# Re-slotted per-group schedule of the attention stages across the PE, ACT, Pool and DVE streams in the fused cross-attention and MoE kernel

A Trainium2 kernel in raw Bass, reviewed for correctness before it was run.

## The reference

~~~python
import numpy as np
import jax
import jax.numpy as jnp
def _softmax(x, axis=-1):
    return jax.nn.softmax(x, axis=axis)
def _gelu(x):
    return jax.nn.gelu(x, approximate=True)
def _silu(x):
    return jax.nn.silu(x)
def _sigmoid(x):
    return jax.nn.sigmoid(x)
def _layernorm(x, axis=-1, eps=1e-05):
    m = jnp.mean(x, axis=axis, keepdims=True)
    v = jnp.var(x, axis=axis, keepdims=True)
    return (x - m) / jnp.sqrt(v + eps)
def _scatter_add(tgt, idx, src, axis=0):
    return tgt.at[idx].add(src)
def _segment_sum(src, seg, n):
    return jax.ops.segment_sum(src, seg, n)
kernel_name = 'mk_xattn_ffn_d1_seqx_r8_8c0a59'
def setup_inputs(seed: int=0):
    np.random.seed(seed)
    _w = jnp.asarray
    def _rec_inputs():
        import jax
        import jax.numpy as jnp
        _rk = jax.random.key(seed)
        x = 2.818e-05 + 1 * jax.random.normal(jax.random.fold_in(_rk, 1), (32, 64, 128), jnp.float32)
        _lenS = 64 - jax.random.randint(jax.random.fold_in(_rk, 7), (32,), 0, max(1, 64 // 4) + 1, jnp.int32)
        _lenS2 = 64 - jax.random.randint(jax.random.fold_in(_rk, 8), (32,), 0, max(1, 64 // 4) + 1, jnp.int32)
        _ctx_1024P = jax.random.normal(jax.random.fold_in(_rk, 11), (32, 16, 128), jnp.float32)
        _ctx_1024c = jax.random.dirichlet(jax.random.fold_in(_rk, 511), 0.3 * jnp.ones((16,), jnp.float32), (32, 64))
        _ctx_1024t = jnp.einsum('bsk,bkd->bsd', _ctx_1024c, _ctx_1024P)
        _ctx_1024t = _ctx_1024t * jax.lax.rsqrt(jnp.mean(jnp.square(_ctx_1024t)) + 1e-12) * 0.953939
        ctx_1024 = -0.000392918 + 0.999932 * (_ctx_1024t + 0.3 * jax.random.normal(jax.random.fold_in(_rk, 611), (32, 64, 128), jnp.float32))
        return (x, ctx_1024)
    x, ctx_1024 = _rec_inputs()
    def _L0_xattn_setup():
        import jax, jax.numpy as jnp
        import numpy as np
        B, L, D = (8, 256, 128)
        key = jax.random.key(seed)
        k1, k2, k3 = jax.random.split(key, 3)
        enc_outputs = jax.random.normal(k1, (B, L, D), dtype=jnp.float32)
        x = jax.random.normal(k2, (B, L, D), dtype=jnp.float32)
        Wq = jax.random.normal(k3, (D, D), dtype=jnp.float32) * (1.0 / np.sqrt(D))
        return {'enc_outputs': enc_outputs, 'x': x, 'Wq': Wq}
    _L0_xattn_all = _L0_xattn_setup()
    _L0_xattn_in = {k: v for k, v in _L0_xattn_all.items() if k in ('Wq',)}
    del _L0_xattn_all
    def _L0_ffn_setup():
        import jax, jax.numpy as jnp
        import numpy as np
        TOP_K = 2
        N_EXPERTS = 8
        key = jax.random.key(seed)
        k_x, k_g, k_w1, k_w2 = jax.random.split(key, 4)
        B, S, d_in, d_hid, d_out, E = (8, 256, 128, 256, 128, N_EXPERTS)
        s_gate = float(np.sqrt(6.0 / (d_in + E)))
        s_w1 = float(np.sqrt(6.0 / (d_in + d_hid)))
        s_w2 = float(np.sqrt(6.0 / (d_hid + d_out)))
        x = jax.random.normal(k_x, (B, S, d_in), dtype=jnp.float32)
        gate_W = jax.random.uniform(k_g, (d_in, E), jnp.float32, -s_gate, s_gate)
        W1 = jax.random.uniform(k_w1, (E, d_in, d_hid), jnp.float32, -s_w1, s_w1)
        b1 = jnp.zeros((E, d_hid), jnp.float32)
        W2 = jax.random.uniform(k_w2, (E, d_hid, d_out), jnp.float32, -s_w2, s_w2)
        b2 = jnp.zeros((E, d_out), jnp.float32)
        return {'x': x, 'gate_W': gate_W, 'W1': W1, 'b1': b1, 'W2': W2, 'b2': b2}
    _L0_ffn_all = _L0_ffn_setup()
    _L0_ffn_in = {k: v for k, v in _L0_ffn_all.items() if k in ('gate_W', 'W1', 'b1', 'W2', 'b2')}
    del _L0_ffn_all
    return {'x': x, 'ctx_1024': ctx_1024, 'L0_xattn_Wq': _L0_xattn_in['Wq'], 'L0_ffn_gate_W': _L0_ffn_in['gate_W'], 'L0_ffn_W1': _L0_ffn_in['W1'], 'L0_ffn_b1': _L0_ffn_in['b1'], 'L0_ffn_W2': _L0_ffn_in['W2'], 'L0_ffn_b2': _L0_ffn_in['b2']}
def reference(x, ctx_1024, L0_xattn_Wq, L0_ffn_gate_W, L0_ffn_W1, L0_ffn_b1, L0_ffn_W2, L0_ffn_b2):
    import jax
    import jax.numpy as jnp
    def _L0_xattn_ref(enc_outputs, x, Wq):
        import jax, jax.numpy as jnp
        import numpy as np
        B, L, D = (8, 256, 128)
        d_k = x.shape[-1]
        q = jnp.einsum('bld,hd->blh', x, Wq)
        k = jnp.einsum('bld,hd->blh', enc_outputs, Wq)
        v = k
        scores = jnp.einsum('bqh,bkh->bqk', q, k) / jnp.sqrt(jnp.float32(d_k))
        Lq, Lk = (scores.shape[1], scores.shape[2])
        causal = jnp.tril(jnp.ones((Lq, Lk), dtype=bool))
        scores = jnp.where(causal, scores, -jnp.inf)
        attn = jax.nn.softmax(scores, axis=-1)
        return jnp.einsum('bqk,bkh->bqh', attn, v)
    def _L0_ffn_ref(x, gate_W, W1, b1, W2, b2):
        import jax, jax.numpy as jnp
        import numpy as np
        TOP_K = 2
        N_EXPERTS = 8
        E = W1.shape[0]
        d_in = x.shape[-1]
        d_out = W2.shape[-1]
        x_flat = x.reshape(-1, d_in)
        logits = x_flat @ gate_W
        gates = jax.nn.softmax(logits, axis=-1)
        tk_g, tk_i = jax.lax.top_k(gates, TOP_K)
        tk_g = tk_g / (jnp.sum(tk_g, axis=-1, keepdims=True) + 1e-08)
        cw = jnp.sum(jax.nn.one_hot(tk_i, E, dtype=x.dtype) * tk_g[..., None], axis=1)
        out = x_flat
        for e in range(E):
            h = jax.nn.relu(x_flat @ W1[e] + b1[e])
            out = out + cw[:, e:e + 1] * (h @ W2[e] + b2[e])
        return out.reshape(x.shape[:-1] + (d_out,))
    x = x + _L0_xattn_ref(ctx_1024, _layernorm(x, axis=-1), L0_xattn_Wq)
    x = x + _L0_ffn_ref(_layernorm(x, axis=-1), L0_ffn_gate_W, L0_ffn_W1, L0_ffn_b1, L0_ffn_W2, L0_ffn_b2)
    return x
_drawn_inputs = setup_inputs
def setup_inputs(seed=0):
    import zlib
    import numpy as np
    out = dict(_drawn_inputs(seed))
    spreads = {'L0_ffn_b1': (0.0, 0.296), 'L0_ffn_b2': (0.0, 0.1)}
    factors = {}
    for name, (base, spread) in spreads.items():
        noise = np.random.default_rng([zlib.crc32(name.encode()), seed]).standard_normal(out[name].shape)
        drawn = base * np.exp(spread * noise) if base else spread * noise
        out[name] = jnp.asarray(drawn.astype(out[name].dtype))
    for name, factor in factors.items():
        out[name] = (out[name] * factor).astype(out[name].dtype)
    return out
~~~

## The kernel before

This version deadlocked:

~~~text
DeadlockException: Deadlock detected!
simulate(): machine quiescent with 8 timeline(s) still parked — deadlock:
  core 0 I-1562: parked on SemWait { wait: SyncWait { sync_type: semaphore, id: 157, ant_name: Some("z_ps"), wait_mode: sem_ge_imm, wait_value: Some(17), wait_reg: None }, receive_overhead_ns: 4 }
  core 0 I-1828: parked on SemWait { wait: SyncWait { sync_type: semaphore, id: 158, ant_name: Some("h_ready"), wait_mode: sem_ge_imm, wait_value: Some(17), wait_reg: None }, receive_overhead_ns: 8 }
  core 0 I-2223: parked on SemWait { wait: SyncWait { sync_type: semaphore, id: 159, ant_name: Some("hhi_ready"), wait_mode: sem_ge_imm, wait_value: Some(17), wait_reg: None }, receive_overhead_ns: 7 }
  core 0 I-2225: parked on DeviceAcquire { device: Engine { engine: DVE, component: WAIT_STAGE }, role: OTHER, parts: DeviceParts { mask: 65535, mode: 0 } }
  core 0 I-2227: parked on DeviceAcquire { device: Engine { engine: DVE, component: WAIT_STAGE }, role: OTHER, parts: DeviceParts { mask: 65535, mode: 0 } }
  core 0 I-2229: parked on DeviceAcquire { device: Engine { engine: DVE, component: WAIT_STAGE }, role: OTHER, parts: DeviceParts { mask: 65535, mode: 0 } }
  core 0 I-452: parked on SemWait { wait: SyncWait { sync_type: semaphore, id: 147, ant_name: Some("xlo_ready"), wait_mode: sem_ge_imm, wait_value: Some(2), wait_reg: None }, receive_overhead_ns: 12 }
[cut]
~~~

~~~python
import concourse.bass as bass
from concourse import mybir
from contextlib import ExitStack
fp32 = mybir.dt.float32
fp16 = mybir.dt.float16
i32 = mybir.dt.int32
ALU = mybir.AluOpType
ACT = mybir.ActivationFunctionType
AX = mybir.AxisListType
class Chain:
    def __init__(self, engine, semaphore, base=0):
        self.engine, self.semaphore, self.base, self.count = engine, semaphore, base, 0
    def mark(self, instruction):
        instruction.then_inc(self.semaphore, 1)
        self.count += 1
    def wait(self):
        self.engine.wait_ge(self.semaphore, self.base + self.count)
    def link(self, instruction):
        self.mark(instruction)
        self.wait()
def xattn_moe(nc, x, ctx, wq, gate_w, w1, b1, w2, b2, out):
    P = 128
    BATCH, SEQ, D = x.shape
    E, _, HID = w1.shape
    TOKENS = BATCH * SEQ
    TILES = TOKENS // P
    TG = 4
    GROUPS = TILES // TG
    GT = TG * P
    C = HID // P
    EPS = 1e-5
    SCALE = float(D) ** -0.5
    MASKED = 1e30
    SX, SW, SH = 16.0, 64.0, 16.0
    HB = 4
    LO_CREDIT, Y_CREDIT, YF_CREDIT = HB, 1, 2
    NB2 = 3 * 32
    x_v = x.rearrange("b s d -> (b s) d").rearrange("(t p) d -> p t d", p=P)
    ctx_v = ctx.rearrange("b s d -> (b s) d").rearrange("(t p) d -> p t d", p=P)
    out_v = out.rearrange("b s d -> (b s) d").rearrange("(t p) d -> p t d", p=P)
    w2_v = w2.rearrange("e (c p) n -> e p c n", p=P)
    stack = ExitStack()
    with stack:
        def sb(name, shape, dt=fp32):
            return stack.enter_context(nc.sbuf_tensor(name, shape, dt))
        def bank(name):
            return stack.enter_context(nc.psum_tensor(name, [P, 512], fp32))
        def sem(name):
            return stack.enter_context(nc.semaphore(name))
        x_sb = sb("x_sb", [P, TILES, D])
        ctx_sb = sb("ctx_sb", [P, TG, D])
        wq_sb = sb("wq_sb", [P, D])
        gate_sb = sb("gate_sb", [P, E])
        b1_rows = sb("b1_rows", [E * C, P])
        b2_rows = sb("b2_rows", [NB2, D])
        w1_sb = sb("w1_sb", [P, E, HID])
        w2_sb = sb("w2_sb", [P, E, C, D])
        ident = sb("ident", [P, P])
        ident16 = sb("ident16", [P, P], fp16)
        mask = sb("mask", [P, P])
        restart = sb("restart", [P, TG, E])
        half = sb("half", [P, TILES])
        gram = sb("gram", [P, D])
        wqT = sb("wqT", [P, D])
        b1T = sb("b1T", [P, E * C])
        w1_hi = sb("w1_hi", [P, E, HID], fp16)
        w1_lo = sb("w1_lo", [P, E, HID], fp16)
        w2_hi = sb("w2_hi", [P, E, C, D], fp16)
        w2_lo = sb("w2_lo", [P, E, C, D], fp16)
        gate_hi = sb("gate_hi", [P, E], fp16)
        gate_lo = sb("gate_lo", [P, E], fp16)
        b2_cat = sb("b2_cat", [NB2, D], fp16)
        stats = sb("stats", [P, TILES, 6])
        mv = sb("mv", [P, TILES, 2])
        rstd = sb("rstd", [P, TILES])
        xn = sb("xn", [P, TG, D])
        xnT = sb("xnT", [P, TG, P])
        ctxT = sb("ctxT", [P, TG, P])
        gT = sb("gT", [P, TG, P])
        neg_s = sb("neg_s", [P, TG, P])
        neg_max = sb("neg_max", [P, TG])
        probs = sb("probs", [P, TG, P])
        row_sum = sb("row_sum", [P, TG])
        inv_sum = sb("inv_sum", [P, TG])
        probsT = sb("probsT", [P, TG, P])
        uT = sb("uT", [P, TG, P])
        x1 = sb("x1", [P, TG, D])
        stats2 = sb("stats2", [P, TG, 6])
        mv2 = sb("mv2", [P, TG, 2])
        var2 = sb("var2", [P, TG])
        rstd2 = sb("rstd2", [P, TG])
        xf = sb("xf", [P, TG, D])
        logits = sb("logits", [P, TG, E])
        top8 = sb("top8", [P, TG, 8])
        below = sb("below", [P, TG, E])
        gate_exp = sb("gate_exp", [P, TG, E])
        is_second = sb("is_second", [P, TG, E])
        nth = sb("nth", [P, TG, E])
        one_above = sb("one_above", [P, TG])
        above = sb("above", [P, TG, E])
        chosen = sb("chosen", [P, TG, E])
        sum_two = sb("sum_two", [P, TG])
        sum_all = sb("sum_all", [P, TG])
        inv_two = sb("inv_two", [P, TG])
        weight = sb("weight", [P, TG, E])
        weight_y = sb("weight_y", [P, TG, E])
        weight_cat = sb("weight_cat", [P, TG, NB2], fp16)
        weight_catT = sb("weight_catT", [NB2, TG, P], fp16)
        x_hi = sb("x_hi", [P, GROUPS, GT], fp16)
        x_lo = sb("x_lo", [P, GROUPS, GT], fp16)
        h = sb("h", [P, HB, GT])
        h_hi = sb("h_hi", [P, HB, GT], fp16)
        h_lo = sb("h_lo", [P, HB, GT], fp16)
        acc = sb("acc", [P, TILES, D])
        psA, psB, psC, psD = (bank(f"ps{c}") for c in "ABCD")
        psH = [bank(f"psH{i}") for i in range(2)]
        psY = [bank(f"psY{i}") for i in range(2)]
        wq_in, small_in = sem("wq_in"), sem("small_in")
        x_in, ctx_in = [sem("x_in0"), sem("x_in_rest")], sem("ctx_in")
        w_in = [sem(f"w_in{e}") for e in range(E)]
        out_done = sem("out_done")
        const_zero, const_ready = sem("const_zero"), sem("const_ready")
        prep_ps, gram_ready, wqT_ready = sem("prep_ps"), sem("gram_ready"), sem("wqT_ready")
        b1_ready, small_hi, small_lo = sem("b1_ready"), sem("small_hi"), sem("small_lo")
        whi_ready, wlo_ready = sem("whi_ready"), sem("wlo_ready")
        var_ready, rstd_ready, xn_ready = sem("var_ready"), sem("rstd_ready"), sem("xn_ready")
        xnT_ps, xnT_ready, ctxT_ps, ctxT_ready = sem("xnT_ps"), sem("xnT_ready"), sem("ctxT_ps"), sem("ctxT_ready")
        gT_ps, gT_ready, scores_ps, neg_ready = sem("gT_ps"), sem("gT_ready"), sem("scores_ps"), sem("neg_ready")
        probs_ready, probsT_ps, probsT_ready = sem("probs_ready"), sem("probsT_ps"), sem("probsT_ready")
        uT_ps, uT_ready, attn_ps = sem("uT_ps"), sem("uT_ready"), sem("attn_ps")
        x1_ready, var2_ready, rstd2_ready = sem("x1_ready"), sem("var2_ready"), sem("rstd2_ready")
        xf_ready, xfT_ps, xhi_ready, xlo_ready = sem("xf_ready"), sem("xfT_ps"), sem("xhi_ready"), sem("xlo_ready")
        base_ready = sem("base_ready")
        logits_ps, below_ready, gate_exp_ready = sem("logits_ps"), sem("below_ready"), sem("gate_exp_ready")
        cat_ready, catT_ps, catT_ready, b2_ps, b2_added = (
            sem("cat_ready"), sem("catT_ps"), sem("catT_ready"), sem("b2_ps"), sem("b2_added"))
        z_ps, h_ready, hhi_ready, hlo_ready = sem("z_ps"), sem("h_ready"), sem("hhi_ready"), sem("hlo_ready")
        y_ps, y_used = sem("y_ps"), sem("y_used")
        dve_chain = sem("dve_chain")
        block = stack.enter_context(nc.Block())
        def tiles(t):
            return t[:, :].rearrange("p (t n) -> p t n", n=P)
        def over(ap, n):
            return ap.unsqueeze(2).broadcast_to([P, TG, n])
        @block.sync
        def _(sp):
            sp.dma_start(wq_sb[:, :], wq).then_inc(wq_in, 16)
            sp.dma_start(x_sb[:, 0:TG, :], x_v[:, 0:TG, :]).then_inc(x_in[0], 16)
            sp.dma_start(ctx_sb[:, :, :], ctx_v[:, 0:TG, :]).then_inc(ctx_in, 16)
            sp.dma_start(gate_sb[:, :], gate_w).then_inc(small_in, 16)
            sp.dma_start(b1_rows[:, :], b1.rearrange("e (c p) -> (e c) p", p=P)).then_inc(small_in, 16)
            for q in range(3):
                sp.dma_start(b2_rows[32 * q:32 * q + E, :], b2).then_inc(small_in, 16)
            def weights(e):
                sp.dma_start(w1_sb[:, e, :], w1[e, :, :]).then_inc(w_in[e], 16)
                sp.dma_start(w2_sb[:, e, :, :], w2_v[e, :, :, :]).then_inc(w_in[e], 16)
            for e in range(0, 4):
                weights(e)
            sp.dma_start(x_sb[:, TG:, :], x_v[:, TG:, :]).then_inc(x_in[1], 16)
            for e in range(4, E):
                weights(e)
            def next_context(a):
                sp.wait_ge(uT_ps, a)
                sp.dma_start(ctx_sb[:, :, :], ctx_v[:, bass.ts(a, TG), :]).then_inc(ctx_in, 16)
            def store(g):
                sp.wait_ge(y_used, YF_CREDIT + (g + 1) * E)
                sp.dma_start(out_v[:, bass.ts(g, TG), :], acc[:, bass.ts(g, TG), :]).then_inc(out_done, 16)
            next_context(1)
            for g in range(0, GROUPS - 2):
                next_context(g + 2)
                store(g)
            store(GROUPS - 2)
            store(GROUPS - 1)
            sp.wait_ge(out_done, 16 * GROUPS)
        @block.tensor
        def _(pe):
            def transposes(bank_ap, src, ready):
                for t in range(TG):
                    last = nc.tensor.transpose(bank_ap[:, t, :], src[:, t, :], ident[:, :])
                last.then_inc(ready, 1)
            def xn_ctx_transposes(a):
                pe.wait_ge(xn_ready, a + 1)
                transposes(tiles(psA), xn, xnT_ps)
                pe.wait_ge(ctx_in, 16 * (a + 1))
                transposes(tiles(psB), ctx_sb, ctxT_ps)
            def gram_product(a):
                pe.wait_ge(xnT_ready, a + 1)
                nc.tensor.matmul(psC[:, :], gram[:, :], xnT[:, :, :], start=True, stop=True).then_inc(gT_ps, 1)
            def score_product(a):
                pe.wait_ge(gT_ready, a + 1)
                pe.wait_ge(ctxT_ready, a + 1)
                for t in range(TG):
                    last = nc.tensor.matmul(tiles(psA)[:, t, :], gT[:, t, :], ctxT[:, t, :], start=True, stop=True)
                last.then_inc(scores_ps, 1)
            def probs_transposes(a):
                pe.wait_ge(probs_ready, a + 1)
                transposes(tiles(psB), probs, probsT_ps)
            def context_product(a):
                pe.wait_ge(probsT_ready, a + 1)
                for t in range(TG):
                    last = nc.tensor.matmul(tiles(psC)[:, t, :], ctx_sb[:, t, :], probsT[:, t, :],
                                            start=True, stop=True)
                last.then_inc(uT_ps, 1)
            def value_product(a, first):
                pe.wait_ge(uT_ready, a + 1)
                if not first:
                    pe.wait_ge(b2_added, a)
                for t in range(TG):
                    last = nc.tensor.matmul(tiles(psD)[:, t, :], uT[:, t, :], wqT[:, :], start=True, stop=True)
                last.then_inc(attn_ps, 1)
            def xf_transposes(a):
                pe.wait_ge(xf_ready, a + 1)
                transposes(tiles(psA), xf, xfT_ps)
            def logit_product(a):
                pe.wait_ge(xlo_ready, a + 1)
                for t in range(TG):
                    o = psB[:, t * E:(t + 1) * E]
                    hi, lo = (v[:, a, t * P:(t + 1) * P] for v in (x_hi, x_lo))
                    nc.tensor.matmul(o, hi, gate_hi[:, :], start=True, stop=False)
                    nc.tensor.matmul(o, hi, gate_lo[:, :], start=False, stop=False)
                    last = nc.tensor.matmul(o, lo, gate_hi[:, :], start=False, stop=True)
                last.then_inc(logits_ps, 1)
            cat_ps = psD[0:NB2, 0:TG * P // 2].bitcast(fp16).rearrange("p (t n) -> p t n", n=P)
            def cat_transposes(g):
                pe.wait_ge(cat_ready, g + 1)
                for t in range(TG):
                    last = nc.tensor.transpose(cat_ps[:, t, :], weight_cat[:, t, :], ident16[:, :])
                last.then_inc(catT_ps, 1)
            def b2_product(g):
                pe.wait_ge(catT_ready, g + 1)
                for t in range(TG):
                    last = nc.tensor.matmul(tiles(psD)[:, t, :], weight_catT[:, t, :], b2_cat[:, :],
                                            start=True, stop=True)
                last.then_inc(b2_ps, 1)
            def hidden_product(g, e, first=False):
                u = (g * E + e) * C
                if e == 0:
                    pe.wait_ge(xlo_ready, g + 1)
                for c in range(C):
                    if not first:
                        pe.wait_ge(h_ready, u + c - 1)
                    w = slice(c * P, (c + 1) * P)
                    nc.tensor.matmul(psH[c][:, :], w1_hi[:, e, w], x_hi[:, g, :], start=True, stop=False)
                    nc.tensor.matmul(psH[c][:, :], w1_hi[:, e, w], x_lo[:, g, :], start=False, stop=False)
                    nc.tensor.matmul(psH[c][:, :], w1_lo[:, e, w], x_hi[:, g, :], start=False,
                                     stop=True).then_inc(z_ps, 1)
            def output_product(g, e):
                n = g * E + e
                i = e % 2
                pe.wait_ge(hlo_ready, LO_CREDIT + (n + 1) * C)
                pe.wait_ge(y_used, n + 1)
                for t in range(TG):
                    for c in range(C):
                        hi = h_hi[:, C * i + c, t * P:(t + 1) * P]
                        lo = h_lo[:, C * i + c, t * P:(t + 1) * P]
                        o = tiles(psY[i])[:, t, :]
                        nc.tensor.matmul(o, hi, w2_hi[:, e, c, :], start=(c == 0), stop=False)
                        nc.tensor.matmul(o, hi, w2_lo[:, e, c, :], start=False, stop=False)
                        last = nc.tensor.matmul(o, lo, w2_hi[:, e, c, :], start=False, stop=(c == C - 1))
                last.then_inc(y_ps, 1)
            def group(g, attention):
                a = g + 1
                slots = {2: lambda: cat_transposes(g), 4: lambda: b2_product(g)}
                if attention:
                    slots.update({1: lambda: xn_ctx_transposes(a), 3: lambda: gram_product(a),
                                  5: lambda: score_product(a), 7: lambda: probs_transposes(a),
                                  9: lambda: context_product(a), 10: lambda: value_product(a, False),
                                  13: lambda: xf_transposes(a), 15: lambda: logit_product(a)})
                for e in range(E):
                    if e < E - 1:
                        hidden_product(g, e + 1)
                    elif attention:
                        hidden_product(g + 1, 0)
                    slots.get(2 * e, lambda: None)()
                    output_product(g, e)
                    slots.get(2 * e + 1, lambda: None)()
            pe.sem_inc(y_ps, Y_CREDIT)
            pe.wait_ge(const_ready, 1)
            pe.wait_ge(wq_in, 16)
            nc.tensor.matmul(psC[:, 0:D], wq_sb[:, :], wq_sb[:, :], start=True, stop=True)
            nc.tensor.transpose(psC[:, D:2 * D], wq_sb[:, :], ident[:, :]).then_inc(prep_ps, 1)
            xn_ctx_transposes(0)
            pe.wait_ge(wqT_ready, 1)
            gram_product(0)
            pe.wait_ge(small_in, 16 * 5)
            nc.tensor.transpose(psD[:, 0:E * C], b1_rows[:, :], ident[0:E * C, 0:E * C]).then_inc(prep_ps, 1)
            score_product(0)
            probs_transposes(0)
            context_product(0)
            pe.wait_ge(b1_ready, 1)
            value_product(0, True)
            xf_transposes(0)
            pe.wait_ge(small_lo, 1)
            pe.wait_ge(wlo_ready, 1)
            hidden_product(0, 0, first=True)
            logit_product(0)
            pe.wait_ge(wlo_ready, E)
            for g in range(0, GROUPS - 1):
                group(g, True)
            group(GROUPS - 1, False)
        @block.scalar
        def _(act):
            def copy(dst, src, ready, scale=1.0):
                nc.scalar.activation(dst, src, ACT.Copy, scale=scale).then_inc(ready, 1)
            def transposed(a):
                act.wait_ge(xnT_ps, a + 1)
                copy(xnT[:, :, :], tiles(psA), xnT_ready)
                act.wait_ge(ctxT_ps, a + 1)
                copy(ctxT[:, :, :], tiles(psB), ctxT_ready)
            def gram_out(a):
                act.wait_ge(gT_ps, a + 1)
                copy(gT[:, :, :], tiles(psC), gT_ready)
            def softmax(a):
                act.wait_ge(neg_ready, a + 1)
                for t in range(TG):
                    last = nc.scalar.activation(probs[:, t, :], neg_s[:, t, :], ACT.Exp, bias=neg_max[:, t:t + 1],
                                                scale=-1.0, accum_out=row_sum[:, t:t + 1])
                last.then_inc(probs_ready, 1)
            def probs_out(a):
                act.wait_ge(probsT_ps, a + 1)
                copy(probsT[:, :, :], tiles(psB), probsT_ready)
            def context_out(a):
                act.wait_ge(uT_ps, a + 1)
                copy(uT[:, :, :], tiles(psC), uT_ready)
            def x_hi_part(a):
                act.wait_ge(xfT_ps, a + 1)
                copy(x_hi[:, a, :], psA[:, :], xhi_ready, scale=SX)
            def gate_exps(a):
                act.wait_ge(below_ready, a + 1)
                nc.scalar.activation(gate_exp[:, :, :], below[:, :, :], ACT.Exp).then_inc(gate_exp_ready, 1)
            cat_ps = psD[0:NB2, 0:TG * P // 2].bitcast(fp16).rearrange("p (t n) -> p t n", n=P)
            def cat_out(g):
                act.wait_ge(catT_ps, g + 1)
                copy(weight_catT[:, :, :], cat_ps, catT_ready)
            def hidden_relu(g, e):
                u = (g * E + e) * C
                i = e % 2
                for c in range(C):
                    act.wait_ge(z_ps, u + c + 1)
                    act.wait_ge(hlo_ready, u + c + 1)
                    nc.scalar.activation(h[:, C * i + c, :], psH[c][:, :], ACT.Relu,
                                         bias=b1T[:, e * C + c:e * C + c + 1],
                                         scale=SH / (SX * SW)).then_inc(h_ready, 1)
            def group(g, attention):
                a = g + 1
                slots = {0: lambda: gate_exps(g), 2: lambda: cat_out(g)}
                if attention:
                    slots.update({1: lambda: transposed(a), 3: lambda: gram_out(a), 6: lambda: softmax(a),
                                  7: lambda: probs_out(a), 9: lambda: context_out(a), 13: lambda: x_hi_part(a)})
                for e in range(E):
                    if e < E - 1:
                        hidden_relu(g, e + 1)
                    elif attention:
                        hidden_relu(g + 1, 0)
                    slots.get(2 * e, lambda: None)()
                    slots.get(2 * e + 1, lambda: None)()
            act.wait_ge(prep_ps, 1)
            copy(gram[:, :], psC[:, 0:D], gram_ready, scale=-SCALE)
            copy(wqT[:, :], psC[:, D:2 * D], wqT_ready)
            transposed(0)
            gram_out(0)
            act.wait_ge(prep_ps, 2)
            copy(b1T[:, :], psD[:, 0:E * C], b1_ready, scale=SH)
            act.wait_ge(b1_ready, 1)
            def weight_hi(e):
                act.wait_ge(w_in[e], 32)
                nc.scalar.activation(w1_hi[:, e, :], w1_sb[:, e, :], ACT.Copy, scale=SW)
                copy(w2_hi[:, e, :, :], w2_sb[:, e, :, :], whi_ready, scale=SW)
            weight_hi(0)
            softmax(0)
            weight_hi(1)
            probs_out(0)
            weight_hi(2)
            context_out(0)
            for e in range(3, E):
                weight_hi(e)
            x_hi_part(0)
            hidden_relu(0, 0)
            for g in range(0, GROUPS - 1):
                group(g, True)
            group(GROUPS - 1, False)
        @block.gpsimd
        def _(pool):
            nc.gpsimd.memset(ident[:, :], 0.0).then_inc(const_zero, 1)
            nc.gpsimd.memset(ident16[:, :], 0.0).then_inc(const_zero, 1)
            nc.gpsimd.memset(mask[:, :], 0.0).then_inc(const_zero, 1)
            pool.wait_ge(const_zero, 3)
            nc.gpsimd.affine_select(out=ident[:, :], in_=ident[:, :], compare_op=ALU.not_equal, fill=1.0, base=0,
                                    pattern=[[-1, P]], channel_multiplier=1).then_inc(const_ready, 1)
            nc.gpsimd.affine_select(out=ident16[:, :], in_=ident16[:, :], compare_op=ALU.not_equal, fill=1.0,
                                    base=0, pattern=[[-1, P]], channel_multiplier=1).then_inc(const_zero, 1)
            nc.gpsimd.affine_select(out=mask[:, :], in_=mask[:, :], compare_op=ALU.is_ge, fill=MASKED, base=0,
                                    pattern=[[-1, P]], channel_multiplier=1).then_inc(const_zero, 1)
            pool.wait_ge(const_zero, 5)
            nc.gpsimd.memset(mask[SEQ:P, 0:SEQ], MASKED).then_inc(const_zero, 1)
            pool.wait_ge(const_zero, 6)
            nc.gpsimd.memset(restart[:, :, :], 1.0).then_inc(const_zero, 1)
            pool.wait_ge(const_zero, 7)
            nc.gpsimd.memset(restart[:, :, 0:1], 0.0)
            nc.gpsimd.memset(half[:, :], -0.5).then_inc(const_ready, 1)
            nc.gpsimd.memset(weight_cat[:, :, :], 0.0).then_inc(const_ready, 1)
            nc.gpsimd.memset(b2_cat[:, :], 0.0).then_inc(const_ready, 1)
            pool.wait_ge(const_ready, 4)
            def inv_std(dst, var, n, ready):
                nc.gpsimd.tensor_tensor(dst, var, half[:, 0:n], ALU.pow).then_inc(ready, 1)
            def attention_rstd(a):
                pool.wait_ge(var2_ready, a + 1)
                inv_std(rstd2[:, :], var2[:, :], TG, rstd2_ready)
            def base_sum(a):
                pool.wait_ge(xf_ready, a + 1)
                nc.gpsimd.tensor_tensor(acc[:, bass.ts(a, TG), :], x1[:, :, :], xf[:, :, :],
                                        ALU.add).then_inc(base_ready, 1)
            def hidden_hi(g, e):
                n = g * E + e
                i = e % 2
                for c in range(C):
                    pool.wait_ge(h_ready, n * C + c + 1)
                    if c == 0:
                        pool.wait_ge(y_ps, n)
                    nc.gpsimd.tensor_copy(h_hi[:, C * i + c, :], h[:, C * i + c, :]).then_inc(hhi_ready, 1)
            def group(g, attention):
                for e in range(E):
                    if e < E - 1:
                        hidden_hi(g, e + 1)
                    elif attention:
                        hidden_hi(g + 1, 0)
                    if e == 6 and attention:
                        attention_rstd(g + 1)
                        base_sum(g + 1)
            pool.wait_ge(var_ready, 1)
            inv_std(rstd[:, 0:TG], mv[:, 0:TG, 1], TG, rstd_ready)
            attention_rstd(0)
            base_sum(0)
            pool.wait_ge(var_ready, 2)
            inv_std(rstd[:, TG:], mv[:, TG:, 1], TILES - TG, rstd_ready)
            nc.gpsimd.wait_ge(h_ready, 1)
            nc.gpsimd.tensor_copy(h_hi[:, 0, :], h[:, 0, :]).then_inc(hhi_ready, 1)
            nc.gpsimd.wait_ge(h_ready, 2)
            nc.gpsimd.tensor_copy(h_hi[:, 1, :], h[:, 1, :]).then_inc(hhi_ready, 1)
            for g in range(0, GROUPS - 1):
                group(g, True)
            group(GROUPS - 1, False)
        @block.vector
        def _(dve):
            def first_norm_stats(t0, t1, chain):
                for t in range(t0, t1):
                    last = nc.vector.bn_stats(stats[:, t, :], x_sb[:, t, :])
                chain.link(last)
                for t in range(t0, t1):
                    last = nc.vector.bn_aggr(mv[:, t, :], stats[:, t, :])
                chain.link(last)
                nc.vector.tensor_scalar(mv[:, t0:t1, 1], mv[:, t0:t1, 1], EPS, None, ALU.add).then_inc(var_ready, 1)
            def first_norm(g):
                for t in range(TG):
                    i = g * TG + t
                    last = nc.vector.tensor_scalar(xn[:, t, :], x_sb[:, i, :], mv[:, i, 0:1], rstd[:, bass.ds(i, 1)],
                                                   ALU.subtract, ALU.mult)
                last.then_inc(xn_ready, 1)
            def mask_and_max(a, chain):
                dve.wait_ge(scores_ps, a + 1)
                for t in range(TG):
                    last = nc.vector.tensor_tensor_reduce(
                        out=neg_s[:, t, :], in0=tiles(psA)[:, t, :], in1=mask[:, :], scale=1.0, scalar=3e38,
                        op0=ALU.add, op1=ALU.min, accum_out=neg_max[:, t:t + 1])
                last.then_inc(neg_ready, 1)
            def residual_and_norm(a, chain):
                dve.wait_ge(probs_ready, a + 1)
                chain.link(nc.vector.reciprocal(inv_sum[:, :], row_sum[:, :]))
                dve.wait_ge(attn_ps, a + 1)
                for t in range(TG):
                    last = nc.vector.scalar_tensor_tensor(
                        out=x1[:, t, :], in0=tiles(psD)[:, t, :], scalar=inv_sum[:, t:t + 1],
                        in1=x_sb[:, a * TG + t, :], op0=ALU.mult, op1=ALU.add)
                chain.link(last)
                for t in range(TG):
                    last = nc.vector.bn_stats(stats2[:, t, :], x1[:, t, :])
                chain.link(last)
                for t in range(TG):
                    last = nc.vector.bn_aggr(mv2[:, t, :], stats2[:, t, :])
                chain.link(last)
                nc.vector.tensor_scalar(var2[:, :], mv2[:, :, 1], EPS, None, ALU.add).then_inc(var2_ready, 1)
            def second_norm(a):
                dve.wait_ge(rstd2_ready, a + 1)
                for t in range(TG):
                    last = nc.vector.tensor_scalar(xf[:, t, :], x1[:, t, :], mv2[:, t, 0:1], rstd2[:, t:t + 1],
                                                   ALU.subtract, ALU.mult)
                last.then_inc(xf_ready, 1)
            def x_lo_part(a):
                dve.wait_ge(xhi_ready, a + 1)
                nc.vector.scalar_tensor_tensor(out=x_lo[:, a, :], in0=psA[:, :], scalar=SX, in1=x_hi[:, a, :],
                                               op0=ALU.mult, op1=ALU.subtract).then_inc(xlo_ready, 1)
            def gate(a, chain):
                TT = nc.vector.tensor_tensor
                dve.wait_ge(logits_ps, a + 1)
                chain.link(nc.vector.tensor_scalar(logits[:, :, :], psB[:, 0:TG * E].rearrange("p (t e) -> p t e", e=E),
                                                   1.0 / (SX * SW), None, ALU.mult))
                for t in range(TG):
                    last = nc.vector.max(top8[:, t, :], logits[:, t, :])
                chain.link(last)
                first, second = top8[:, :, 0], top8[:, :, 1]
                TT(below[:, :, :], logits[:, :, :], over(first, E), ALU.subtract).then_inc(below_ready, 1)
                TT(is_second[:, :, :], logits[:, :, :], over(second, E), ALU.is_equal)
                TT(one_above[:, :], first, second, ALU.is_gt)
                chain.link(TT(above[:, :, :], logits[:, :, :], over(second, E), ALU.is_gt))
                chain.link(nc.vector.tensor_tensor_scan(
                    nth[:, :, :].rearrange("p t e -> p (t e)"), restart[:, :, :].rearrange("p t e -> p (t e)"),
                    is_second[:, :, :].rearrange("p t e -> p (t e)"), 0.0, ALU.mult, ALU.add))
                chain.link(TT(nth[:, :, :], nth[:, :, :], over(one_above[:, :], E), ALU.add))
                chain.link(nc.vector.scalar_tensor_tensor(out=chosen[:, :, :], in0=nth[:, :, :], scalar=2.0,
                                                          in1=is_second[:, :, :], op0=ALU.is_le, op1=ALU.mult))
                chain.link(TT(chosen[:, :, :], chosen[:, :, :], above[:, :, :], ALU.add))
                dve.wait_ge(gate_exp_ready, a + 1)
                chain.link(TT(chosen[:, :, :], chosen[:, :, :], gate_exp[:, :, :], ALU.mult))
                nc.vector.reduce_sum(sum_two[:, :], chosen[:, :, :], axis=AX.X)
                chain.link(nc.vector.reduce_sum(sum_all[:, :], gate_exp[:, :, :], axis=AX.X))
                chain.link(nc.vector.scalar_tensor_tensor(out=sum_two[:, :], in0=sum_all[:, :], scalar=1e-8,
                                                          in1=sum_two[:, :], op0=ALU.mult, op1=ALU.add))
                chain.link(nc.vector.reciprocal(inv_two[:, :], sum_two[:, :]))
                chain.link(TT(weight[:, :, :], chosen[:, :, :], over(inv_two[:, :], E), ALU.mult))
                dve.wait_ge(y_used, YF_CREDIT + a * E)
                nc.vector.tensor_scalar(weight_y[:, :, :], weight[:, :, :], 1.0 / (SH * SW), None, ALU.mult)
                nc.vector.tensor_scalar(weight_cat[:, :, 64:64 + E], weight[:, :, :], SX, None, ALU.mult)
                chain.link(nc.vector.tensor_scalar(weight_cat[:, :, 0:E], weight[:, :, :], SX, None, ALU.mult))
                nc.vector.scalar_tensor_tensor(out=weight_cat[:, :, 32:32 + E], in0=weight[:, :, :], scalar=SX,
                                               in1=weight_cat[:, :, 0:E], op0=ALU.mult,
                                               op1=ALU.subtract).then_inc(cat_ready, 1)
                dve.wait_ge(cat_ready, a + 1)
            def hidden_lo(g, e):
                n = g * E + e
                i = e % 2
                for c in range(C):
                    dve.wait_ge(hhi_ready, n * C + c + 1)
                    nc.vector.tensor_tensor(h_lo[:, C * i + c, :], h[:, C * i + c, :], h_hi[:, C * i + c, :],
                                            ALU.subtract).then_inc(hlo_ready, 1)
            def add_expert(g, e, last_expert=False):
                n = g * E + e
                dve.wait_ge(y_ps, Y_CREDIT + n + 1)
                if e == 0:
                    dve.wait_ge(base_ready, g + 1)
                else:
                    dve.wait_ge(y_used, YF_CREDIT + n)
                for t in range(TG):
                    o = acc[:, g * TG + t, :]
                    last = nc.vector.scalar_tensor_tensor(out=o, in0=tiles(psY[e % 2])[:, t, :],
                                                          scalar=weight_y[:, t, e:e + 1], in1=o,
                                                          op0=ALU.mult, op1=ALU.add)
                last.then_inc(y_used, 1)
            def add_b2(g):
                dve.wait_ge(b2_ps, g + 1)
                dve.wait_ge(y_used, YF_CREDIT + g * E + 3)
                o = acc[:, bass.ts(g, TG), :]
                nc.vector.scalar_tensor_tensor(out=o, in0=tiles(psD), scalar=1.0 / (SX * SW), in1=o,
                                               op0=ALU.mult, op1=ALU.add).then_inc(b2_added, 1)
                dve.wait_ge(b2_added, g + 1)
            LINKS = 3 + 14
            def group(g, attention, chain):
                a = g + 1
                slots = {5: lambda: add_b2(g)}
                if attention:
                    slots.update({1: lambda: first_norm(a), 6: lambda: mask_and_max(a, chain),
                                  11: lambda: residual_and_norm(a, chain), 12: lambda: second_norm(a),
                                  14: lambda: x_lo_part(a)})
                slots[0] = lambda: gate(g, chain)
                for e in range(E):
                    if e < E - 1:
                        hidden_lo(g, e + 1)
                    elif attention:
                        hidden_lo(g + 1, 0)
                    slots.get(2 * e, lambda: None)()
                    add_expert(g, e)
                    slots.get(2 * e + 1, lambda: None)()
            dve.sem_inc(hlo_ready, LO_CREDIT)
            dve.sem_inc(y_used, YF_CREDIT)
            chain = Chain(dve, dve_chain)
            dve.wait_ge(x_in[0], 16)
            first_norm_stats(0, TG, chain)
            dve.wait_ge(rstd_ready, 1)
            first_norm(0)
            dve.wait_ge(small_in, 16 * 5)
            dve.wait_ge(const_ready, 4)
            nc.vector.tensor_scalar(gate_hi[:, :], gate_sb[:, :], SW, None, ALU.mult)
            rows = [slice(32 * q, 32 * q + E) for q in range(3)]
            for r in rows:
                last = nc.vector.tensor_scalar(b2_cat[r, :], b2_rows[r, :], SW, None, ALU.mult)
            last.then_inc(small_hi, 1)
            dve.wait_ge(small_hi, 1)
            nc.vector.scalar_tensor_tensor(out=gate_lo[:, :], in0=gate_sb[:, :], scalar=SW, in1=gate_hi[:, :],
                                           op0=ALU.mult, op1=ALU.subtract)
            nc.vector.scalar_tensor_tensor(out=b2_cat[rows[2], :], in0=b2_rows[rows[2], :], scalar=SW,
                                           in1=b2_cat[rows[2], :], op0=ALU.mult,
                                           op1=ALU.subtract).then_inc(small_lo, 1)
            def weight_lo(e):
                dve.wait_ge(whi_ready, e + 1)
                nc.vector.scalar_tensor_tensor(out=w1_lo[:, e, :], in0=w1_sb[:, e, :], scalar=SW, in1=w1_hi[:, e, :],
                                               op0=ALU.mult, op1=ALU.subtract)
                nc.vector.scalar_tensor_tensor(out=w2_lo[:, e, :, :], in0=w2_sb[:, e, :, :], scalar=SW,
                                               in1=w2_hi[:, e, :, :], op0=ALU.mult,
                                               op1=ALU.subtract).then_inc(wlo_ready, 1)
            mask_and_max(0, chain)
            weight_lo(0)
            weight_lo(1)
            residual_and_norm(0, chain)
            second_norm(0)
            weight_lo(2)
            x_lo_part(0)
            weight_lo(3)
            dve.wait_ge(x_in[1], 16)
            first_norm_stats(TG, TILES, chain)
            for e in range(4, E):
                weight_lo(e)
            dve.wait_ge(rstd_ready, 2)
            hidden_lo(0, 0)
            LINKS_BEFORE = chain.count
            for g in range(0, GROUPS - 1):
                inner = Chain(dve, dve_chain, LINKS_BEFORE + g * LINKS)
                group(g, True, inner)
                assert inner.count == LINKS, inner.count
            group(GROUPS - 1, False, Chain(dve, dve_chain, LINKS_BEFORE + (GROUPS - 1) * LINKS))
_INS = ['x', 'ctx_1024', 'L0_xattn_Wq', 'L0_ffn_gate_W', 'L0_ffn_W1', 'L0_ffn_b1', 'L0_ffn_W2', 'L0_ffn_b2']
_OUTS = [((32, 64, 128), 'float32')]
def kernel(**inputs):
    import numpy as _np
    import concourse.bacc as _bacc
    from concourse import mybir as _mybir
    from concourse.bass_utils import run_bass_kernel_spmd as _run
    nc = _bacc.Bacc("TRN2", target_bir_lowering=False, num_devices=1)
    arrays, args = {}, []
    for name in _INS:
        a = _np.ascontiguousarray(inputs[name])
        arrays[f"in_{name}_dram"] = a
        args.append(nc.dram_tensor(f"in_{name}_dram", a.shape, _mybir.dt.from_np(a.dtype), kind="ExternalInput").ap())
    for i, (shape, dtype) in enumerate(_OUTS):
        dt = _mybir.dt.from_np(_np.dtype(dtype))
        args.append(nc.dram_tensor(f"out_{i}_dram", shape, dt, kind="ExternalOutput").ap())
    xattn_moe(nc, *args)
    r = _run(nc, [arrays], core_ids=[0])
    return r.results[0]["out_0_dram"]
~~~

## The change

The kernel pipelines the attention of token group g+1 into the expert loop of group g, placing each attention stage in a numbered slot between expert steps on every engine. The earlier slot tables deadlocked: PE waited on `xlo_ready` for the next group's first hidden product, while DVE computed `x_lo_part` only after waiting for that product's results. The change moves the attention stages earlier. `first_norm` now runs before the expert loop and `x_lo_part` finishes in slot 13, so the next group's activations exist before PE, ACT, Pool and DVE turn to its first expert.

~~~diff
--- before.py
+++ after.py
@@ -259,14 +259,14 @@
                         last = nc.tensor.matmul(o, lo, w2_hi[:, e, c, :], start=False, stop=(c == C - 1))
                 last.then_inc(y_ps, 1)
             def group(g, attention):
                 a = g + 1
-                slots = {2: lambda: cat_transposes(g), 4: lambda: b2_product(g)}
+                slots = {3: lambda: cat_transposes(g), 5: lambda: b2_product(g)}
                 if attention:
-                    slots.update({1: lambda: xn_ctx_transposes(a), 3: lambda: gram_product(a),
-                                  5: lambda: score_product(a), 7: lambda: probs_transposes(a),
-                                  9: lambda: context_product(a), 10: lambda: value_product(a, False),
-                                  13: lambda: xf_transposes(a), 15: lambda: logit_product(a)})
+                    slots.update({1: lambda: xn_ctx_transposes(a), 2: lambda: gram_product(a),
+                                  4: lambda: score_product(a), 6: lambda: probs_transposes(a),
+                                  7: lambda: context_product(a), 9: lambda: value_product(a, False),
+                                  12: lambda: xf_transposes(a), 14: lambda: logit_product(a)})
                 for e in range(E):
                     if e < E - 1:
                         hidden_product(g, e + 1)
                     elif attention:
@@ -342,12 +342,12 @@
                                          bias=b1T[:, e * C + c:e * C + c + 1],
                                          scale=SH / (SX * SW)).then_inc(h_ready, 1)
             def group(g, attention):
                 a = g + 1
-                slots = {0: lambda: gate_exps(g), 2: lambda: cat_out(g)}
+                slots = {0: lambda: gate_exps(g), 3: lambda: cat_out(g)}
                 if attention:
-                    slots.update({1: lambda: transposed(a), 3: lambda: gram_out(a), 6: lambda: softmax(a),
-                                  7: lambda: probs_out(a), 9: lambda: context_out(a), 13: lambda: x_hi_part(a)})
+                    slots.update({1: lambda: transposed(a), 2: lambda: gram_out(a), 5: lambda: softmax(a),
+                                  6: lambda: probs_out(a), 7: lambda: context_out(a), 12: lambda: x_hi_part(a)})
                 for e in range(E):
                     if e < E - 1:
                         hidden_relu(g, e + 1)
                     elif attention:
@@ -423,9 +423,9 @@
                     if e < E - 1:
                         hidden_hi(g, e + 1)
                     elif attention:
                         hidden_hi(g + 1, 0)
-                    if e == 6 and attention:
+                    if e == 5 and attention:
                         attention_rstd(g + 1)
                         base_sum(g + 1)
             pool.wait_ge(var_ready, 1)
             inv_std(rstd[:, 0:TG], mv[:, 0:TG, 1], TG, rstd_ready)
@@ -556,12 +556,13 @@
             def group(g, attention, chain):
                 a = g + 1
                 slots = {5: lambda: add_b2(g)}
                 if attention:
-                    slots.update({1: lambda: first_norm(a), 6: lambda: mask_and_max(a, chain),
-                                  11: lambda: residual_and_norm(a, chain), 12: lambda: second_norm(a),
-                                  14: lambda: x_lo_part(a)})
+                    slots.update({-1: lambda: first_norm(a), 4: lambda: mask_and_max(a, chain),
+                                  9: lambda: residual_and_norm(a, chain), 11: lambda: second_norm(a),
+                                  13: lambda: x_lo_part(a)})
                 slots[0] = lambda: gate(g, chain)
+                slots.get(-1, lambda: None)()
                 for e in range(E):
                     if e < E - 1:
                         hidden_lo(g, e + 1)
                     elif attention:
~~~

## The check

The check is the build for the chip, then a run in the instruction-level simulator with its race detector on. The run must end, and the outputs must be finite and agree with the reference within bounds. The ways it can end:

A. it passes
B. a data race: two accesses to the same memory (SBUF, PSUM or DRAM) that nothing orders, a PSUM bank conflict among them
C. a semaphore race: a wait that different increments can meet, or an increment or clear that is not ordered with a wait and can change what the wait sees
D. deadlock or hang: instructions wait on each other for ever, whether the build finds the cycle, the simulator stops, or the run times out
E. NaN or inf turns up in an output or on the way
F. wrong values: finite, but they differ from the reference by more than the check allows
G. a read of memory that was never written or still holds another tile's data, or an access out of bounds
H. the build refuses the kernel: no space, an operand or instruction that the hardware rules do not allow, or a check of the builder such as low-precision accumulation
I. the chip stops the program with an error

## The review, before the run

**Deadlock, traced for g=0, a=1.**
- The old cycle is cut. `x_lo_part(1)` sits in DVE slot 13, before `hidden_lo(1, 0)` at e=7. It needs `xhi_ready` 2, which ACT gives in slot 12 after PE's slot 12 `xf_transposes`.
- `xf_transposes` needs `second_norm` in DVE slot 11. That needs Pool's `attention_rstd` after `hidden_hi(0, 6)`, which needs `var2_ready` from DVE slot 9, which needs `value_product` in PE slot 9. That in turn needs `b2_added` 1 from DVE slot 5 and `uT_ready` 2 from ACT slot 7. Every edge points backwards.
- Pool's `base_sum` at e=5 waits for `xf_ready` 2. DVE reaches that after `hidden_lo(0, 6)`, whose `hhi_ready` Pool has already given.
- ACT slots 2 and 3 (`gram_out`, `cat_out`) follow the PE order of slots 2 and 3.
- The last group keeps only gate, cat, b2 and `add_b2`. No cycle found.

**Counts.**
- DVE chain links are 13 in `gate` and 4 in `residual_and_norm`, so 17 matches `LINKS`.
- The credits for h (4 slots), `psY` (2) and `h_hi`/`h_lo` are unchanged and fit their buffers.

**Bank by bank.**
- psA: `xn` transposes follow `x_lo_part(g)`, because PE waited `xlo_ready` at `hidden_product(g, 0)`. Scores follow `xnT_ready`. `xf` transposes follow `mask_and_max` through `xf_ready`. Safe.
- psC: `gram_product` follows `uT_ready`, and `context_product` follows `gT_ready`. Safe.
- psD: cat follows `cat_ready`, b2 follows `catT_ready`, and value follows `pe.wait_ge(b2_added, a)`. Safe.
- psB: `probs_transposes` follows `ctxT_ready`, and `logit_product` follows `probsT_ready`. The remaining hand-over is from the logits of group g to the context transposes of group g+1.

**psB, logits to context transposes.** `gate(g)` on DVE reads `psB[:, 0:TG * E]`, columns 0 to 31. PE slot 1 then runs `transposes(tiles(psB), ctx_sb, ctxT_ps)`, whose tile t=0 overwrites columns 0 to 127. PE may do this only after DVE's read.

PE's waits up to that point in group 0 are:
- `h_ready` 1 and 2, from ACT;
- `hlo_ready` 6, which is credit 4 plus `hidden_lo(0, 0)` in the prologue;
- `y_used` 1, met by the credit alone;
- `xn_ready` 2;
- `ctx_in` 32, which follows `uT_ps` 1.

Before the change, `first_norm(a)` stood in DVE slot 1, after `gate` in slot 0. So `xn_ready` also told PE that the logits had been read. Now `slots.get(-1, lambda: None)()` runs `first_norm` before the loop, ahead of `hidden_lo(g, 1)` and `gate(g)`. `xn_ready` therefore says nothing about psB any more.

ACT's `gate_exps` before `transposed(a)` does not help. It orders `gram_product` in PE slot 2, which comes after the transposes.

In groups 1 and 2 the picture is the same: `y_used >= g*8+1` reaches only experts up to (g-1, 6). No PE wait depends on `gate(g)` before slot 1.

Timing gives no cover either. DVE reaches `gate` only after ACT, Pool and DVE have handled both halves of expert 1, while PE needs only 24 small matmuls and the four `xn` transposes. The Trainium skill's PSUM page says that a PE write and a DVE read on one bank and quadrant must be guarded by a semaphore, and that the hardware does not arbitrate. The first such pair occurs in group 0, so a happens-before detector should object there. A late read would also feed `ctx` values to the router.

**Other reuse.**
- `xn` rewritten early: DVE has already waited `scores_ps` for the previous group, so the old transposes are complete.
- `xf` and `x1`: `base_ready` (waited in `add_expert(g, 0)`) and `xhi_ready` cover both readers.
- `weight_cat` is covered by `b2_ps`. `ctx_sb` is refilled only after `uT_ps`.
- Numerics and layouts are untouched.

**Least trusted place:** the early `first_norm` against PE's write of psB in `xn_ctx_transposes`.

Chances: A 7%, B 85%, C 1%, D 2%, E 1%, F 3%, G 0.5%, H 0.3%, I 0.2%.

Forecast: B

## The result

The version failed with a data race.

~~~text
PsumBankConflict: PSUM bank conflict (core 0): DVE READ(psB) and the earlier PE WRITE(psB) both use PSUM bank 1, partitions 0-31, and nothing orders them: the earlier instruction is PE instruction #88 and engine DVE is only synchronized with PE instructions through #56. Two engines may not access one 2048-byte PSUM bank within the same 32-partition quadrant at the same time, reads included and whether or not their bytes overlap (here partitions 0-127 on PE and 0-127 on DVE): the bank is one single-ported RAM per partition and the hardware does not arbitrate. On trn2 the NEFF runs to completion and NRT reports TRAINIUM_NC_ERROR_TYPE_PSUM_COLLISION (NRT_EXEC_COMPLETED_WITH_ERR, code 1004), a colliding read can return corrupted data and a colliding Activation or DVE write is mostly dropped; measured for every pairing of a PE write, an Activation read or write and a DVE read or write in one block, clean across quadrants and across banks. Order the two with a semaphore wait, or put them on different banks. (neuron-cc's scheduler fences such pairs, in a pass concourse does not run; Tile serializes the accesses to each PSUM bank.)
Prior Instruction I-207 :  PE Matmult out=[dt.float32@psB_set+384:[[512, 128], [1, 128]]] in=[dt.float32@ident_set:[[128, 128], [1, 128]], dt.float32@ctx_sb_set+384:[[512, 128], [1, 128]]] start_tensor_calc=True stop_tensor_calc=True is_transpose=True tile_size=(128, 128) tile_position=(0, 0)  update:S[ctxT_ps]++1
Current Instruction I-2083 : DVE TensorScalarPtr wait:S[logits_ps]>=1 out=[dt.float32@logits_set:[[32, 128], [1, 32]]] in=[dt.float32@psB_set:[[512, 128], [1, 32]], 0.0009765625] op0=AluOpType.mult reverse0=False op1=AluOpType.bypass reverse1=False apply_transpose=False is_tensor_scalar_addr=False is_scalar_tensor_tensor=False is_tensor_tensor_scan=False negate_second_output=False  update:S[dve_chain]++1
~~~

## The repair

A later version passed the same check. Against the failing version:

~~~diff
--- before.py
+++ after.py
@@ -178,10 +178,12 @@
                 for t in range(TG):
                     last = nc.tensor.transpose(bank_ap[:, t, :], src[:, t, :], ident[:, :])
                 last.then_inc(ready, 1)
-            def xn_ctx_transposes(a):
+            def xn_ctx_transposes(a, first=False):
                 pe.wait_ge(xn_ready, a + 1)
                 transposes(tiles(psA), xn, xnT_ps)
                 pe.wait_ge(ctx_in, 16 * (a + 1))
+                if not first:
+                    pe.wait_ge(below_ready, a)
                 transposes(tiles(psB), ctx_sb, ctxT_ps)
             def gram_product(a):
                 pe.wait_ge(xnT_ready, a + 1)
@@ -279,7 +281,7 @@
             pe.wait_ge(wq_in, 16)
             nc.tensor.matmul(psC[:, 0:D], wq_sb[:, :], wq_sb[:, :], start=True, stop=True)
             nc.tensor.transpose(psC[:, D:2 * D], wq_sb[:, :], ident[:, :]).then_inc(prep_ps, 1)
-            xn_ctx_transposes(0)
+            xn_ctx_transposes(0, first=True)
             pe.wait_ge(wqT_ready, 1)
             gram_product(0)
             pe.wait_ge(small_in, 16 * 5)
~~~

## Which parts matter

Each of these was run through the same check:

- only the part of the repair at lines 181 to 181 (from `def xn_ctx_transposes(a):`) of the failing version: failed with a data race, as before
- the repair without its part at lines 185 to 185 (from `transposes(tiles(psB), ctx_sb, ctxT_ps)`) of the failing version: failed with a data race, as before
- the repair without its part at lines 282 to 282 (from `xn_ctx_transposes(0)`) of the failing version: passed the check

## Why

**Cause.** The change moved `first_norm(a)` on DVE from slot 1 to slot -1, run by `slots.get(-1, lambda: None)()` before the expert loop. `gate(g, chain)` stayed in slot 0. Before the change, DVE issued `gate(g)` and then `first_norm(g+1)`, so `xn_ready` at a+1 also implied that `gate(g)` had read the logits in psB. PE's `pe.wait_ge(xn_ready, a + 1)` thus protected `transposes(tiles(psB), ctx_sb, ctxT_ps)`, although its name mentions only `xn`. After the change it says nothing about `gate(g)`'s read of psB. No other PE wait before that write depends on `gate(g)`.

**The message, counted out.** Counting PE matmuls and transposes from the start of the stream:

| PE work | Numbers |
|---|---|
| `wq` product and transpose | 1–2 |
| `xn_ctx_transposes(0)` | 3–10 |
| `gram_product(0)` | 11 |
| `b1` transpose | 12 |
| `score_product(0)` through `xf_transposes(0)`, five stages of four | 13–32 |
| `hidden_product(0, 0)` | 33–38 |
| `logit_product(0)` | 39–50 |
| `hidden_product(0, 1)` | 51–56 |
| `output_product(0, 0)` | 57–80 |
| `xn` transposes for a=1 | 81–84 |
| `ctx` transposes for a=1 | 85–88 |

This count fits both numbers in the message. The write at #88 is the t=3 context transpose of group 1, with output `psB_set+384` and the increment of `ctxT_ps`. The reader waits for `S[logits_ps]>=1`, so it is `gate(0)`.

The bound #56 also follows. Before `gate(0)`, DVE ran `hidden_lo(0, 1)`. That waits on Pool's h_hi copies, which wait on ACT's `h`, which waits on `z_ps` 4, which #56 increments. `logits_ps` 1 comes from #50, which is older.

PE's own waits up to #88 are met by the prologue, the credits, ACT, the context DMA and `first_norm(1)`, which now precedes `gate(0)`: `hlo_ready` 6 is credit 4 plus the two increments of `hidden_lo(0, 0)`, and `y_used` 1 lies within credit 2. None of them needs `gate(0)`.

The named write touches columns 384–511, while the read covers 0–31. They conflict because they share a bank. The t=0 transpose, #85, overwrites columns 0–127 and with them the logits. In the simulated order the PE writes came first, so the gate would have read context data.

The earlier, deadlocked run supports this. Its waits on `z_ps` 17 and `hhi_ready` 17 belong to expert 0 of group 1, so PE and DVE had passed this pair in group 0, and the printed text shows no conflict there.

**The repair.** The cure is `pe.wait_ge(below_ready, a)` before the psB transposes. `gate` increments `below_ready` once per group, after the psB read has been marked and waited for through `chain.link`. So a count of `a` means that gates 0 to a-1 have finished with psB. This is a real ordering of the PE write after the DVE read.

It closes no cycle: `gate(g)` up to `below` needs `hidden_product(g, 1)` and `logit_product(g)`, both earlier in PE's stream.

The runs of parts agree. The new signature alone still raced, and so did the repair without the wait. The repair without `first=True` at the prologue call passed, since at a=0 the wait is for zero. The `first` parameter and its `if` are therefore not part of the cure. An unconditional wait with the old signature would be the smallest form (not run).

**Not settled.** The message reports one conflict, in group 0, so nothing is shown of groups 1 and 2 of the failing version, though the same waits apply there. Why it named #88 rather than #85 is not shown.

## On a chip

Yes, it could do harm: if the PE write and the DVE read overlap, the PSUM page of the Trainium skill says that the chip does not arbitrate, that the run ends with status 1004 and that the colliding read can return wrong data. If the transposes finish before the read, there is no collision, but `gate` takes context values for logits and the routing is silently wrong; this second harm rests on the code, and neither timing was run on a chip.

## The review in hindsight

The forecast was right in letter and in place. The deciding step was to take psB as one bank with several tenants and to list every PE wait before the slot 1 transposes: `h_ready`, `hlo_ready`, `y_used`, `xn_ready` and `ctx_in`. Asking which of them depended on `gate(g)` left none.

The review also saw why the old order was safe: "So `xn_ready` also told PE that the logits had been read." That sentence links the moved line to the lost edge, although neither the moved line nor the edited tables mention psB.

Closing off `gate_exps` as a substitute was needed too. It sits before `transposed(a)` on ACT, so it holds back only what PE does after ACT's copies, and the transposes come before them.

Its remark that PE needs only 24 matmuls and four `xn` transposes matches the instruction count to #88. Its finding of no deadlock and safe hand-overs elsewhere is consistent with the repaired version, which adds one wait and passes.

## What to carry to other kernels

When a stage is moved earlier in one engine's stream, look for what its semaphore proved by position as well as by name: a signal can also stand for earlier work whose completion its engine waited for before raising it. For each PSUM bank with several tenants, name the wait that holds the next PE write until the last reader has finished, and check it again after every re-slotting. Compare whole banks and quadrants, since disjoint columns still collide. Where the edge was only implied, add a wait on a semaphore that the reader raises once its read has completed.
